# Queue priority of the query-projection jobs in the fused attention and density kernel

A Trainium2 kernel in Tile, reviewed for correctness before it was run.

## The reference

~~~python
import numpy as np
import jax
import jax.numpy as jnp
def _softmax(x, axis=-1):
    return jax.nn.softmax(x, axis=axis)
def _gelu(x):
    return jax.nn.gelu(x, approximate=True)
def _silu(x):
    return jax.nn.silu(x)
def _sigmoid(x):
    return jax.nn.sigmoid(x)
def _layernorm(x, axis=-1, eps=1e-5):
    m = jnp.mean(x, axis=axis, keepdims=True)
    v = jnp.var(x, axis=axis, keepdims=True)
    return (x - m) / jnp.sqrt(v + eps)
def _scatter_add(tgt, idx, src, axis=0):
    return tgt.at[idx].add(src)
def _segment_sum(src, seg, n):
    return jax.ops.segment_sum(src, seg, n)
kernel_name = 'mk_conv_preact_d2_conv_nchw192_b24503'
def setup_inputs(seed: int = 0):
    np.random.seed(seed)
    _w = jnp.asarray
    def _rec_inputs():
        import jax
        import jax.numpy as jnp
        _gk = jax.random.key(seed)
        x = -0.0001538 + 1 * jax.random.normal(jax.random.fold_in(_gk, 1), (8, 192, 64, 64), jnp.float32)
        return x
    x = _rec_inputs()
    def _L0_conv_setup():
        import jax, jax.numpy as jnp
        import numpy as np
        B, C, H, W = (8, 192, 64, 64)
        RED = 8
        CR = C // RED
        def prelu(x, a):
            return jnp.where(x >= 0, x, a * x)
        def conv1x1(x, w, b):
            return jnp.einsum('bchw,oc->bohw', x, w) + b[None, :, None, None]
        key = jax.random.key(seed)
        ks = jax.random.split(key, 7)
        scale1 = 1.0 / np.sqrt(C)
        return {'x': jax.random.normal(ks[0], (B, C, H, W), dtype=jnp.float32), 'w1': jax.random.uniform(ks[1], (CR, C), jnp.float32, -scale1, scale1), 'b1': jnp.zeros((CR,), jnp.float32), 'a1': jnp.full((1,), 0.25, jnp.float32), 'w2': jax.random.uniform(ks[2], (CR, C), jnp.float32, -scale1, scale1), 'b2': jnp.zeros((CR,), jnp.float32), 'a2': jnp.full((1,), 0.25, jnp.float32), 'wa': jax.random.uniform(ks[3], (C, C), jnp.float32, -scale1, scale1), 'ba': jnp.zeros((C,), jnp.float32), 'aa': jnp.full((1,), 0.25, jnp.float32)}
    _L0_conv_all = _L0_conv_setup()
    _L0_conv_in = {k: v for k, v in _L0_conv_all.items() if k in ('w1', 'b1', 'a1', 'w2', 'b2', 'a2', 'wa', 'ba', 'aa', )}
    del _L0_conv_all
    def _L1_conv_setup():
        import jax, jax.numpy as jnp
        import numpy as np
        CHANNEL = 192
        FILTERS = (1, 3, 3, 3, 1)
        N_LAYERS = 4
        INIT_SCALE = 10.0
        def _logits_cumulative(logits, ms, bs, fs):
            for i in range(N_LAYERS):
                logits = jnp.einsum('cij,cjn->cin', jax.nn.softplus(ms[i]), logits) + bs[i]
                if i < N_LAYERS - 1:
                    logits = logits + jnp.tanh(fs[i]) * jnp.tanh(logits)
            return logits
        key = jax.random.key(seed)
        keys = jax.random.split(key, 16)
        x = jax.random.normal(keys[0], (16, CHANNEL, 64, 64), dtype=jnp.float32)
        scale = INIT_SCALE ** (1.0 / N_LAYERS)
        inp = {'x': x}
        for i in range(N_LAYERS):
            f_in, f_out = (FILTERS[i], FILTERS[i + 1])
            init = float(np.log(np.expm1(1.0 / scale / f_out)))
            inp[f'm{i}'] = jnp.full((CHANNEL, f_out, f_in), init, dtype=jnp.float32)
            inp[f'b{i}'] = jax.random.uniform(keys[1 + i], (CHANNEL, f_out, 1), minval=-0.5, maxval=0.5, dtype=jnp.float32)
            if i < N_LAYERS - 1:
                inp[f'f{i}'] = jnp.zeros((CHANNEL, f_out, 1), dtype=jnp.float32)
        return inp
    _L1_conv_all = _L1_conv_setup()
    _L1_conv_in = {k: v for k, v in _L1_conv_all.items() if k in ('m0', 'm1', 'm2', 'm3', 'b0', 'b1', 'b2', 'b3', 'f0', 'f1', 'f2', )}
    del _L1_conv_all
    return {
        "x": x,
        "L0_conv_w1": _L0_conv_in["w1"],
        "L0_conv_b1": _L0_conv_in["b1"],
        "L0_conv_a1": _L0_conv_in["a1"],
        "L0_conv_w2": _L0_conv_in["w2"],
        "L0_conv_b2": _L0_conv_in["b2"],
        "L0_conv_a2": _L0_conv_in["a2"],
        "L0_conv_wa": _L0_conv_in["wa"],
        "L0_conv_ba": _L0_conv_in["ba"],
        "L0_conv_aa": _L0_conv_in["aa"],
        "L1_conv_m0": _L1_conv_in["m0"],
        "L1_conv_m1": _L1_conv_in["m1"],
        "L1_conv_m2": _L1_conv_in["m2"],
        "L1_conv_m3": _L1_conv_in["m3"],
        "L1_conv_b0": _L1_conv_in["b0"],
        "L1_conv_b1": _L1_conv_in["b1"],
        "L1_conv_b2": _L1_conv_in["b2"],
        "L1_conv_b3": _L1_conv_in["b3"],
        "L1_conv_f0": _L1_conv_in["f0"],
        "L1_conv_f1": _L1_conv_in["f1"],
        "L1_conv_f2": _L1_conv_in["f2"],
    }
def reference(x, L0_conv_w1, L0_conv_b1, L0_conv_a1, L0_conv_w2, L0_conv_b2, L0_conv_a2, L0_conv_wa, L0_conv_ba, L0_conv_aa, L1_conv_m0, L1_conv_m1, L1_conv_m2, L1_conv_m3, L1_conv_b0, L1_conv_b1, L1_conv_b2, L1_conv_b3, L1_conv_f0, L1_conv_f1, L1_conv_f2):
    import jax
    import jax.numpy as jnp
    def _L0_conv_ref(x, w1, b1, a1, w2, b2, a2, wa, ba, aa):
        import jax, jax.numpy as jnp
        import numpy as np
        B, C, H, W = (8, 192, 64, 64)
        RED = 8
        CR = C // RED
        def prelu(x, a):
            return jnp.where(x >= 0, x, a * x)
        def conv1x1(x, w, b):
            return jnp.einsum('bchw,oc->bohw', x, w) + b[None, :, None, None]
        b, c, h, w = x.shape
        hw = h * w
        q = prelu(conv1x1(x, w1, b1), a1)
        k = prelu(conv1x1(x, w2, b2), a2)
        v = prelu(conv1x1(x, wa, ba), aa)
        q = q.reshape(b, -1, hw).transpose(0, 2, 1)
        k = k.reshape(b, -1, hw)
        score = jax.nn.softmax(jnp.einsum('bnc,bcm->bnm', q, k), axis=2)
        v = v.reshape(b, c, hw).transpose(0, 2, 1)
        out = jnp.einsum('bnm,bmc->bnc', score, v)
        return out.transpose(0, 2, 1).reshape(b, c, h, w)
    def _L1_conv_ref(x, m0, m1, m2, m3, b0, b1, b2, b3, f0, f1, f2):
        import jax, jax.numpy as jnp
        import numpy as np
        CHANNEL = 192
        FILTERS = (1, 3, 3, 3, 1)
        N_LAYERS = 4
        INIT_SCALE = 10.0
        def _logits_cumulative(logits, ms, bs, fs):
            for i in range(N_LAYERS):
                logits = jnp.einsum('cij,cjn->cin', jax.nn.softplus(ms[i]), logits) + bs[i]
                if i < N_LAYERS - 1:
                    logits = logits + jnp.tanh(fs[i]) * jnp.tanh(logits)
            return logits
        ms = (m0, m1, m2, m3)
        bs = (b0, b1, b2, b3)
        fs = (f0, f1, f2)
        B, C, H, W = x.shape
        xr = jnp.transpose(x, (1, 0, 2, 3)).reshape(C, 1, -1)
        lower = _logits_cumulative(xr - 0.5, ms, bs, fs)
        upper = _logits_cumulative(xr + 0.5, ms, bs, fs)
        sign = jax.lax.stop_gradient(-jnp.sign(lower + upper))
        likelihood = jnp.abs(jax.nn.sigmoid(sign * upper) - jax.nn.sigmoid(sign * lower))
        likelihood = jnp.maximum(likelihood, 1e-06)
        likelihood = likelihood.reshape(C, B, H, W)
        return jnp.transpose(likelihood, (1, 0, 2, 3))
    def _gn(v, G=32, eps=1e-5):
        B_, C_, H_, W_ = v.shape
        g = v.reshape(B_, G, C_ // G, H_, W_)
        m = jnp.mean(g, axis=(2, 3, 4), keepdims=True)
        s = jnp.var(g, axis=(2, 3, 4), keepdims=True)
        return ((g - m) / jnp.sqrt(s + eps)).reshape(v.shape)
    def _ln_c(v, eps=1e-6):
        m = jnp.mean(v, axis=1, keepdims=True)
        s = jnp.var(v, axis=1, keepdims=True)
        return (v - m) / jnp.sqrt(s + eps)
    def _ln_t(v, eps=1e-5):
        m = jnp.mean(v, axis=-1, keepdims=True)
        s = jnp.var(v, axis=-1, keepdims=True)
        return (v - m) / jnp.sqrt(s + eps)
    def _to_tokens(v):
        B_, C_, H_, W_ = v.shape
        return v.reshape(B_, C_, H_ * W_).transpose(0, 2, 1)
    def _from_tokens(t, like):
        B_, C_, H_, W_ = like.shape
        return t.transpose(0, 2, 1).reshape(B_, C_, H_, W_)
    x = x + _L0_conv_ref(_gn(x), L0_conv_w1, L0_conv_b1, L0_conv_a1, L0_conv_w2, L0_conv_b2, L0_conv_a2, L0_conv_wa, L0_conv_ba, L0_conv_aa)
    x = x + _L1_conv_ref(_gn(x), L1_conv_m0, L1_conv_m1, L1_conv_m2, L1_conv_m3, L1_conv_b0, L1_conv_b1, L1_conv_b2, L1_conv_b3, L1_conv_f0, L1_conv_f1, L1_conv_f2)
    return x
_drawn_inputs = setup_inputs
def setup_inputs(seed=0):
    import zlib
    import numpy as np
    out = dict(_drawn_inputs(seed))
    spreads = {'L0_conv_b1': (0.0, 2.0),
     'L0_conv_b2': (0.0, 2.0),
     'L0_conv_ba': (0.0, 0.1),
     'L1_conv_m0': (-1.5790714025497437, 0.6),
     'L1_conv_m1': (-1.5790714025497437, 0.6),
     'L1_conv_m2': (-1.5790714025497437, 0.6),
     'L1_conv_m3': (-0.2813340127468109, 0.6),
     'L1_conv_f0': (0.0, 2.0),
     'L1_conv_f1': (0.0, 2.0),
     'L1_conv_f2': (0.0, 2.0)}
    factors = {'L1_conv_b0': 200.0, 'L1_conv_b1': 176.301, 'L1_conv_b2': 200.0, 'L1_conv_b3': 196.094}
    for name, (base, spread) in spreads.items():
        noise = np.random.default_rng([zlib.crc32(name.encode()), seed]).standard_normal(out[name].shape)
        drawn = base * np.exp(spread * noise) if base else spread * noise
        out[name] = jnp.asarray(drawn.astype(out[name].dtype))
    for name, factor in factors.items():
        out[name] = (out[name] * factor).astype(out[name].dtype)
    return out
~~~

## The kernel before

This version read memory that it had not written, or went out of bounds:

~~~text
RuntimeError: Attempt to read data for sbuf tensor q_0_3_2152 (id: 236) accessed memory that's potentially conflicting with
  - q_0_1_763 (line 446, id: 114)
~~~

~~~python
from collections import deque
from contextlib import ExitStack
import concourse.bass as bass
import concourse.tile as tile
from concourse import mybir
from concourse.masks import make_identity
from concourse._compat import with_exitstack
F32 = mybir.dt.float32
AF = mybir.ActivationFunctionType
ALU = mybir.AluOpType
AX = mybir.AxisListType
PSUM = bass.MemoryType.PSUM
@with_exitstack
def kernel_body(
    ctx: ExitStack,
    tc: tile.TileContext,
    x: bass.AP,
    w1t: bass.AP,
    b1: bass.AP,
    a1: bass.AP,
    w2t: bass.AP,
    b2: bass.AP,
    a2: bass.AP,
    wat: bass.AP,
    ba: bass.AP,
    aa: bass.AP,
    m0: bass.AP,
    m1: bass.AP,
    m2: bass.AP,
    m3: bass.AP,
    c0: bass.AP,
    c1: bass.AP,
    c2: bass.AP,
    c3: bass.AP,
    f0: bass.AP,
    f1: bass.AP,
    f2: bass.AP,
    out: bass.AP,
):
    nc = tc.nc
    B, C, H, W = x.shape
    N = H * W
    CR = w1t.shape[1]
    F = 512
    NB = N // F
    NC = NB // 2
    R = C // 3
    STEPS = 16
    IMG = NB * STEPS
    LEAD = STEPS + 6
    last = B * IMG
    xv = x.rearrange("b (r g) y z -> b r g (y z)", g=3)
    ov = out.rearrange("b (r g) y z -> b r g (y z)", g=3)
    const = ctx.enter_context(tc.tile_pool(name="const", bufs=1))
    xpool = ctx.enter_context(tc.tile_pool(name="xpool", bufs=3))
    xin = ctx.enter_context(tc.tile_pool(name="xin", bufs=2))
    vpool = ctx.enter_context(tc.tile_pool(name="vpool", bufs=1))
    fold = ctx.enter_context(tc.tile_pool(name="fold", bufs=1))
    kpool = ctx.enter_context(tc.tile_pool(name="kpool", bufs=2))
    work = ctx.enter_context(tc.tile_pool(name="work", bufs=1))
    small = ctx.enter_context(tc.tile_pool(name="small", bufs=2))
    dens = ctx.enter_context(tc.tile_pool(name="dens", bufs=1))
    ps_sc = ctx.enter_context(tc.tile_pool(name="ps_sc", bufs=1, space=PSUM))
    ps_mx = ctx.enter_context(tc.tile_pool(name="ps_mx", bufs=1, space=PSUM))
    ps_b = ctx.enter_context(tc.tile_pool(name="ps_b", bufs=1, space=PSUM))
    turns = []
    for i in range(2):
        turn = ps_b.tile([128, 2, F], F32, tag=f"b{i}", name=f"b{i}")
        turns.append(turn)
    ctx.enter_context(tc.manual_schedule())
    def load(t, b, c):
        for s in range(2):
            at = s * N // 2 + c * F
            nc.sync.dma_start(out=t[R * s : R * s + R], in_=xv[b, :, :, at : at + F])
    xi = {}
    free = {"xi": 2, "xc": 3}
    def visit(b, c, what):
        free["xi"] -= 1
        t = xin.tile([128, 3, F], F32, tag="xi", name=f"xi_{what}_{b}_{c}")
        load(t, b, c)
        xi[what, b, c] = t
    def leave(b, c, what):
        free["xi"] += 1
        xi.pop((what, b, c))
    visit(0, 0, "st")
    visit(0, 1, "st")
    ident = const.tile([128, 128], F32, name="ident")
    make_identity(nc, ident)
    gavg = const.tile([128, 128], F32, name="gavg")
    gq = gavg.rearrange("p (s a b) -> p s a b", s=2, b=2)
    idq = ident.rearrange("p (s a b) -> p s a b", s=2, b=2)
    gs = const.tile([128, R // 2], F32, name="gs")
    nc.vector.tensor_tensor(gs, idq[:, 0, :, 0], idq[:, 0, :, 1], ALU.add)
    nc.vector.tensor_tensor(gs, gs, idq[:, 1, :, 0], ALU.add)
    nc.vector.tensor_tensor(gs, gs, idq[:, 1, :, 1], ALU.add)
    nc.vector.tensor_scalar(gs, gs, 0.25, None, ALU.mult)
    for s in range(2):
        for i in range(2):
            nc.vector.tensor_copy(gq[:, s, :, i], gs)
    slope = const.tile([128, 3], F32, name="slope")
    for i, a in enumerate((a1, a2, aa)):
        nc.scalar.dma_start(out=slope[:, i : i + 1], in_=a.partition_broadcast(128))
    nslope = const.tile([128, 3], F32, name="nslope")
    nc.vector.tensor_scalar(nslope, slope, -1.0, None, ALU.mult)
    w1r = const.tile([128, 3, 128], F32, name="w1r")
    w2r = const.tile([128, 3, 128], F32, name="w2r")
    wa_sb = const.tile([128, 3, C], F32, name="wa_sb")
    bq = const.tile([128, 2], F32, name="bq")
    bk = const.tile([128, 2], F32, name="bk")
    ba_row = const.tile([128, C], F32, name="ba_row")
    one_row = const.tile([128, 128], F32, name="one_row")
    for t in (w1r, w2r, bq, ba_row, one_row):
        nc.vector.memset(t, 0.0)
    nc.vector.memset(one_row[0:1], 1.0)
    nc.vector.memset(one_row[R : R + 1], 1.0)
    nc.vector.tensor_reduce(out=bk[:, 0:1], in_=ident[:, CR::32], axis=AX.X, op=ALU.add)
    for k in range(4):
        nc.scalar.dma_start(out=bq[32 * k : 32 * k + CR, 0:1], in_=b1.unsqueeze(1))
        nc.scalar.dma_start(out=bk[32 * k : 32 * k + CR, 0:1], in_=b2.unsqueeze(1))
    for t in (bq, bk):
        nc.vector.tensor_scalar(t[:, 1:2], t[:, 0:1], -1.0, None, ALU.mult)
    bufs = []
    for i in range(17):
        buf = dens.tile([128, 2 * F], F32, tag=f"d{i}", name=f"d{i}")
        bufs.append(buf)
    st = bufs[0]
    s1 = st[:, 0 : 3 * CR].rearrange("p (g o) -> p g o", g=3)
    s2 = st[:, 3 * CR : 6 * CR].rearrange("p (g o) -> p g o", g=3)
    sa = st[:, 6 * CR : 6 * CR + 3 * C].rearrange("p (g o) -> p g o", g=3)
    sb = st[:, 6 * CR + 3 * C : 6 * CR + 4 * C]
    for s in range(2):
        p = slice(R * s, R * s + R)
        nc.scalar.dma_start(out=s1[p], in_=w1t.rearrange("(r g) o -> r g o", g=3))
        nc.scalar.dma_start(out=s2[p], in_=w2t.rearrange("(r g) o -> r g o", g=3))
        nc.scalar.dma_start(out=sa[p], in_=wat.rearrange("(r g) o -> r g o", g=3))
        nc.scalar.dma_start(out=sb[R * s : R * s + 1], in_=ba.unsqueeze(0))
    for k in range(4):
        at = slice(32 * k, 32 * k + CR)
        nc.vector.tensor_copy(w1r[:, :, at], s1)
        p = slice(R * (k % 2), R * (k % 2) + R)
        nc.vector.tensor_copy(w2r[p, :, at], s2[p])
    for g in range(3):
        nc.vector.tensor_copy(
            wa_sb[:, g, :].rearrange("p (h r) -> p h r", h=3),
            sa[:, g, :].rearrange("p (r h) -> p h r", h=3),
        )
    for s in range(2):
        p = slice(R * s, R * s + 1)
        nc.vector.tensor_copy(
            ba_row[p].rearrange("p (h r) -> p h r", h=3),
            sb[p].rearrange("p (r h) -> p h r", h=3),
        )
    negmax = const.tile([128, 4, 128], F32, name="negmax")
    nc.gpsimd.memset(negmax, 0.0)
    mm = const.tile([128, 3, 24], F32, name="mm")
    cb = const.tile([128, 3, 10], F32, name="cb")
    ff = const.tile([128, 3, 9], F32, name="ff")
    for src, dst, at, n in (
        (m0, mm, 0, 3), (m1, mm, 3, 9), (m2, mm, 12, 9), (m3, mm, 21, 3),
        (c0, cb, 0, 3), (c1, cb, 3, 3), (c2, cb, 6, 3), (c3, cb, 9, 1),
        (f0, ff, 0, 3), (f1, ff, 3, 3), (f2, ff, 6, 3),
    ):
        for s in range(2):
            nc.scalar.dma_start(
                out=dst[R * s : R * s + R, :, at : at + n],
                in_=src.rearrange("(r g) i j -> r g (i j)", g=3),
            )
    wsp = const.tile([128, 3, 24], F32, name="wsp")
    tf = const.tile([128, 3, 9], F32, name="tf")
    la = const.tile([128, 3, 3], F32, name="la")
    lb = const.tile([128, 3, 3], F32, name="lb")
    lc = const.tile([128, 3, 9], F32, name="lc")
    sp = bufs[1][:, 0:432].rearrange("p (a g n) -> p a g n", a=6, g=3)
    e = sp[:, 0]
    nc.vector.scalar_tensor_tensor(e, mm, -1.0, mm, ALU.mult, ALU.max)
    nc.scalar.activation(e, e, AF.Exp, scale=-1.0)
    d = sp[:, 1]
    nc.vector.tensor_scalar(d, e, 2.0, None, ALU.add)
    nc.vector.reciprocal(d, d)
    s = sp[:, 2]
    nc.vector.tensor_tensor(s, e, d, ALU.mult)
    z = sp[:, 3]
    nc.vector.tensor_tensor(z, s, s, ALU.mult)
    p = sp[:, 4]
    nc.vector.tensor_scalar(p, z, 1.0 / 15.0, None, ALU.mult)
    for k in (13.0, 11.0, 9.0, 7.0, 5.0, 3.0):
        nc.vector.scalar_tensor_tensor(p, p, 1.0 / k, z, ALU.add, ALU.mult)
    nc.vector.scalar_tensor_tensor(p, p, 1.0, s, ALU.add, ALU.mult)
    nc.vector.tensor_scalar(d, mm, 0.0, None, ALU.max)
    nc.vector.scalar_tensor_tensor(wsp, p, 2.0, d, ALU.mult, ALU.add)
    nc.scalar.activation(tf, ff, AF.Tanh)
    q = sp[:, 5, :, 0:3]
    nc.vector.tensor_copy(lb, cb[:, :, 3:6])
    for j in range(3):
        w1j = wsp[:, :, 3 + j : 12 : 3]
        nc.vector.tensor_tensor(
            lc[:, :, j::3], w1j, tf[:, :, j : j + 1].to_broadcast([128, 3, 3]), ALU.mult
        )
        nc.vector.tensor_tensor(
            q, w1j, cb[:, :, j : j + 1].to_broadcast([128, 3, 3]), ALU.mult
        )
        nc.vector.tensor_tensor(lb, lb, q, ALU.add)
        dst = q if j else la
        nc.vector.tensor_tensor(
            dst, w1j, wsp[:, :, j : j + 1].to_broadcast([128, 3, 3]), ALU.mult
        )
        if j:
            nc.vector.tensor_tensor(la, la, q, ALU.add)
    wx = const.tile([128, 3, 2, 3], F32, name="wx")
    bx = const.tile([128, 2, 3, 2, 3], F32, name="bx")
    nc.vector.tensor_copy(wx[:, :, 0, :], wsp[:, :, 0:3])
    nc.vector.tensor_copy(wx[:, :, 1, :], la)
    for i, k in enumerate((-0.5, 0.5)):
        nc.vector.scalar_tensor_tensor(
            bx[:, i, :, 0, :], wsp[:, :, 0:3], k, cb[:, :, 0:3], ALU.mult, ALU.add
        )
        nc.vector.scalar_tensor_tensor(bx[:, i, :, 1, :], la, k, lb, ALU.mult, ALU.add)
    due = {}
    now = [0]
    def at(t, fn, cost=0.0, act=0.0, pe=0.0):
        due.setdefault(max(t, now[0]), []).append((fn, cost, act, pe))
    credit = {"DVE": 0.0, "ACT": 0.0}
    units = deque()
    jobs = deque()
    guest = [0]
    stream = [False]
    loads = deque()
    def job(parts, first=False):
        hold = max(p[0] + p[5] for p in parts)
        (jobs.appendleft if first else jobs.append)((hold, parts))
    def misc():
        return turns[(now[0] // STEPS + 1) % 2]
    def request(kind, fn):
        loads.append((kind, fn))
    def run_due(t):
        todo = due.get(t, [])
        i = 0
        while i < len(todo):
            fn, cost, act, pe = todo[i]
            fn()
            credit["DVE"] += pe - cost
            credit["ACT"] += pe - act
            i += 1
        due.pop(t, None)
    def work_off(t, rate):
        now[0] = t
        run_due(t)
        while jobs and guest[0] <= t:
            hold, parts = jobs[0]
            p = t % STEPS
            if stream[0] and (p < 4 or p + hold > STEPS - 1):
                break
            jobs.popleft()
            guest[0] = t + hold
            for k, fn, cost, act, pe, _ in parts:
                at(t + k, fn, cost, act, pe)
            run_due(t)
        held = set()
        for kind, fn in list(loads):
            if free[kind] > 0 and kind not in held:
                loads.remove((kind, fn))
                fn()
            else:
                held.add(kind)
        density_step(t, rate)
    stats = {}
    norms = {}
    def norm_stat(key, k, src):
        if key not in stats:
            stats[key] = small.tile(
                [128, 24, 6], F32, tag="st", bufs=3, name=f"st_{key[0]}_{key[1]}"
            )
        nc.vector.bn_stats(stats[key][:, k, :], src)
    def norm_end(key, n, t, then=None):
        nm = f"{key[0]}_{key[1]}"
        cell = {}
        def first():
            mv = cell["mv"] = small.tile([128, 2], F32, tag="mv", name=f"mv_{nm}")
            nc.vector.bn_aggr(mv, stats.pop(key)[:, 0:n, :])
        def mean():
            pm = cell["pm"] = misc()
            nc.tensor.matmul(pm[:, 0, 0:2], lhsT=gavg, rhs=cell["mv"], start=True, stop=True)
        def second():
            mv, pm = cell["mv"], cell["pm"]
            res = cell["res"] = small.tile([128, 2], F32, tag="nrm", bufs=4, name=f"nrm_{nm}")
            nc.vector.tensor_copy(res, pm[:, 0, 0:2])
            dv = cell["dv"] = small.tile([128, 2], F32, tag="dv", name=f"dv_{nm}")
            nc.vector.tensor_tensor(dv[:, 0:1], mv[:, 0:1], res[:, 0:1], ALU.subtract)
            nc.vector.tensor_tensor(dv[:, 0:1], dv[:, 0:1], dv[:, 0:1], ALU.mult)
            nc.vector.tensor_copy(dv[:, 1:2], dv[:, 0:1])
        def variance():
            pm = cell["pm"]
            nc.tensor.matmul(pm[:, 1, 0:2], lhsT=gavg, rhs=cell["dv"], start=True, stop=True)
        def third():
            res, pm = cell["res"], cell["pm"]
            ve = cell["ve"] = small.tile([128, 1], F32, tag="ve", name=f"ve_{nm}")
            nc.vector.tensor_tensor(ve, res[:, 1:2], pm[:, 1, 0:1], ALU.add)
            nc.vector.tensor_scalar(ve, ve, 1e-5, None, ALU.add)
            at(now[0] + 1, root, 0.0, 2.8)
            at(now[0] + 2, fourth, 1.5)
        def root():
            sq = cell["sq"] = small.tile([128, 1], F32, tag="sq", name=f"sq_{nm}")
            nc.scalar.activation(sq, cell["ve"], AF.Sqrt)
        def fourth():
            res, ve, sq = cell["res"], cell["ve"], cell["sq"]
            rq = small.tile([128, 1], F32, tag="rq", name=f"rq_{nm}")
            nc.vector.reciprocal(rq, sq)
            nc.vector.tensor_tensor(rq, rq, ve, ALU.mult)
            nc.vector.tensor_tensor(rq, rq, sq, ALU.add)
            nc.vector.tensor_scalar(rq, rq, 0.5, None, ALU.mult)
            nc.vector.reciprocal(res[:, 1:2], rq)
            norms[key] = res
            if key[1] == 1:
                nmr = small.tile([128, 1], F32, tag="nmr", name=f"nmr_{nm}")
                nc.vector.scalar_tensor_tensor(
                    nmr, res[:, 0:1], -1.0, res[:, 1:2], ALU.mult, ALU.mult
                )
                wn = small.tile([128, 3, 2, 3], F32, tag="wn", name=f"wn_{nm}")
                nc.vector.tensor_scalar(wn, wx, res[:, 1:2], None, ALU.mult)
                bn = small.tile([128, 2, 3, 2, 3], F32, tag="bn", name=f"bn_{nm}")
                for i in range(2):
                    nc.vector.scalar_tensor_tensor(
                        bn[:, i].rearrange("p a b c -> p (a b c)"),
                        wx.rearrange("p a b c -> p (a b c)"), nmr,
                        bx[:, i].rearrange("p a b c -> p (a b c)"), ALU.mult, ALU.add,
                    )
                norms[key] = wn, bn
            if then:
                then()
        def begin():
            job([
                (0, mean, 0.0, 0.0, 0.4, 0), (1, second, 0.8, 0.0, 0.0, 0),
                (2, variance, 0.0, 0.0, 0.4, 0), (3, third, 0.4, 0.0, 0.0, 1),
            ])
        at(t, first, 0.4)
        at(t + 1, begin)
    wf = {}
    def weights(b, then):
        res = norms[b, 0]
        cell = {}
        def scale():
            for k, src, n in (("q", w1r, 2), ("k", w2r, 1), ("v", wa_sb, 1)):
                d = wf[k, b] = fold.tile(
                    [128, 3, src.shape[2]], F32, tag=f"w{k}", bufs=n, name=f"w{k}_{b}"
                )
                nc.scalar.activation(d, src, AF.Copy, scale=res[:, 1:2])
            mb = cell["mb"] = fold.tile([128, 128], F32, tag="mb", name=f"mb_{b}")
            nc.vector.tensor_copy(mb, res[:, 0:1].to_broadcast([128, 128]))
        def products():
            pf = cell["pf"] = misc()
            p = slice(0, R)
            for g in range(3):
                nc.tensor.matmul(
                    pf[:, 0, 0:2], lhsT=wf["q", b][p, g, :], rhs=res[p, 0:2],
                    start=g == 0, stop=g == 2,
                )
            for g in range(3):
                nc.tensor.matmul(
                    pf[:, 0, 2:4], lhsT=wf["k", b][:, g, :], rhs=res[:, 0:2],
                    start=g == 0, stop=g == 2,
                )
            for g in range(3):
                nc.tensor.matmul(
                    pf[:, 1, 0:C], lhsT=cell["mb"][p], rhs=wf["v", b][p, g, :],
                    start=g == 0, stop=g == 2,
                )
        def offsets():
            pf = cell["pf"]
            for k, src, at_, n in (("bq", bq, 0, 2), ("bk", bk, 2, 1)):
                d = wf[k, b] = fold.tile([128, 2], F32, tag=k, bufs=n, name=f"{k}_{b}")
                nc.vector.tensor_tensor(
                    d[:, 0:1], src[:, 0:1], pf[:, 0, at_ : at_ + 1], ALU.subtract
                )
                nc.vector.tensor_scalar(d[:, 1:2], d[:, 0:1], -1.0, None, ALU.mult)
            d = wf["ba", b] = fold.tile([128, C], F32, tag="ba", name=f"ba_{b}")
            nc.vector.tensor_tensor(d, ba_row, pf[:, 1, 0:C], ALU.subtract)
            then()
        at(now[0] + 1, scale, 0.3, 2.0)
        at(now[0] + 3, lambda: job([
            (0, products, 0.0, 0.0, 2.0, 0), (1, offsets, 1.0, 0.0, 0.0, 1),
        ]))
    kt = {}
    vt = {}
    vtiles = []
    for i in range(NC + 2):
        v = vpool.tile([128, 2, 4, C + 1], F32, tag=f"v{i}", name=f"v{i}")
        nc.gpsimd.memset(v[:, :, :, C : C + 1], 1.0)
        vtiles.append(v)
    qt = {}
    def prelu(dst, src, nm, bias, nslope):
        n = 1
        for k in src.shape[1:]:
            n *= k
        parts = []
        def first():
            for i in range(2):
                u = work.tile([128, 768], F32, tag=f"pr{i}", name=f"pr{i}_{nm}")
                parts.append(u)
            for u, sign, k in zip(parts, (1.0, -1.0), (0, 1)):
                u = u[bias[1], 0:n] if bias else u[:, 0:n]
                if len(src.shape) == 3:
                    u = u.rearrange("p (a n) -> p a n", a=src.shape[1])
                if bias:
                    nc.scalar.activation(
                        u, src, AF.Relu, bias=bias[0][bias[1], k : k + 1], scale=sign
                    )
                else:
                    nc.scalar.activation(u, src, AF.Relu, scale=sign)
        def last():
            for i, d in enumerate(dst):
                m = n // len(dst)
                a, c_ = (
                    u[bias[1] if bias else slice(0, 128), m * i : m * i + m] for u in parts
                )
                if len(d.shape) == 3:
                    a, c_ = (u.rearrange("p (a n) -> p a n", a=d.shape[1]) for u in (a, c_))
                nc.vector.scalar_tensor_tensor(d, c_, nslope, a, ALU.mult, ALU.add)
        return first, last
    def keys(b, c, what, done=None):
        t = xi[what, b, c]
        cell = {}
        def begin():
            if b not in kt:
                kt[b] = kpool.tile([128, N // 4], F32, tag="k", name=f"k_{b}")
            pk = misc()
            for g in range(3):
                nc.tensor.matmul(
                    pk[:, 0, :], lhsT=wf["k", b][:, g, :], rhs=t[:, g, :], start=g == 0, stop=g == 2
                )
            p = slice(64 * (c % 2), 64 * (c % 2) + 64)
            u = (c // 2) * F
            cell["first"], cell["last"] = prelu(
                [kt[b][p, u : u + F]], pk[p, 0, :], f"k_{b}_{c}", (wf["bk", b], p), nslope[p, 1:2]
            )
            if done:
                done()
        job([
            (0, begin, 0.0, 0.0, 2.6, 0), (1, lambda: cell["first"](), 0.0, 1.4, 0.0, 0),
            (2, lambda: cell["last"](), 0.75, 0.0, 0.0, -1),
        ])
    def queries(b, c, what, done=None):
        t = xi[what, b, c]
        every = slice(0, 128)
        cell = {}
        def begin():
            q = qt[b, c] = work.tile([128, 2, F], F32, tag="q", bufs=2, name=f"q_{b}_{c}")
            pq = cell["pq"] = misc()
            for g in range(3):
                for s in range(2):
                    p = slice(R * s, R * s + R)
                    nc.tensor.matmul(
                        pq[:, s, :], lhsT=wf["q", b][p, g, :], rhs=t[p, g, :],
                        start=g == 0, stop=g == 2,
                    )
            for s in range(2):
                half(s)
            if done:
                done()
        def half(s):
            cell[s] = prelu(
                [qt[b, c][:, s, :]], cell["pq"][:, s, :], f"q_{b}_{c}_{s}", (wf["bq", b], every),
                nslope[:, 0:1],
            )
        job([
            (0, begin, 0.0, 0.0, 2.6, 0), (1, lambda: cell[0][0](), 0.0, 1.4, 0.0, 0),
            (2, lambda: cell[0][1](), 0.75, 0.0, 0.0, 0),
            (2, lambda: cell[1][0](), 0.0, 1.4, 0.0, 0),
            (3, lambda: cell[1][1](), 0.75, 0.0, 0.0, -1),
        ])
    def values(b, c, i, what, done=None):
        t = xi[what, b, c]
        cell = {}
        def begin():
            v = vt[b, c] = vtiles[(NC * b + c) % len(vtiles)]
            pv = misc()
            for j in range(2):
                k = 2 * i + j
                for g in range(4):
                    for s in range(2):
                        p = slice(R * s, R * s + R)
                        nc.tensor.matmul(
                            pv[:, s, j * C : j * C + C],
                            lhsT=t[p, g, k * 128 : k * 128 + 128] if g < 3 else one_row[p],
                            rhs=wf["v", b][p, g, :] if g < 3 else wf["ba", b][p],
                            start=g == 0, stop=g == 3,
                        )
            cell["first"], cell["last"] = prelu(
                [v[:, s, 2 * i : 2 * i + 2, 0:C] for s in range(2)],
                pv[:, :, 0 : 2 * C], f"v_{b}_{c}_{i}", None, nslope[:, 2:3],
            )
            if done:
                done()
        job([
            (0, begin, 0.0, 0.0, 2.8, 0), (1, lambda: cell["first"](), 0.0, 1.62, 0.0, 0),
            (2, lambda: cell["last"](), 1.2, 0.0, 0.0, -1),
        ])
    rowmax = {}
    def tile_of(q, n, j):
        a = (n % 2) * 256 + (j % 2) * 128
        return q[:, j // 2, a : a + 128]
    def max_step(m):
        b, n, i = m // IMG, m % IMG // STEPS, m % STEPS
        if b >= B:
            return
        if i == 0:
            rowmax[b, n] = small.tile([128, 4, 4], F32, tag="rm", bufs=3, name=f"rm_{b}_{n}")
        j, k = divmod(i, 4)
        sc = ps_mx.tile([128, 2, F], F32, tag="mx", name=f"mx_{b}_{n}_{i}")
        for s in range(2):
            g = 2 * (k % 2) + s
            r = slice(32 * g, 32 * g + CR)
            u = (k // 2) * F
            nc.tensor.matmul(
                sc[:, s, :], lhsT=tile_of(qt[b, n // 2], n, j)[r], rhs=kt[b][r, u : u + F],
                start=True, stop=True,
            )
        nc.vector.tensor_reduce(
            out=rowmax[b, n][:, j, k : k + 1], in_=sc, axis=AX.XY, op=ALU.max
        )
        if i == STEPS - 1:
            max_end(b, n)
    def max_end(b, n):
        rm = small.tile([128, 4], F32, tag="rn", name=f"rn_{b}_{n}")
        nm = negmax
        cell = {}
        def collect():
            nc.vector.tensor_reduce(
                out=rm, in_=rowmax.pop((b, n)), axis=AX.X, op=ALU.max, negate=True
            )
            nc.vector.tensor_copy(nm[:, :, CR::32], rm.unsqueeze(2).to_broadcast([128, 4, 4]))
        def turn():
            pt = cell["pt"] = misc()
            for t in range(4):
                nc.tensor.transpose(pt[:, 0, t * 128 : (t + 1) * 128], nm[:, t, :], ident)
        def add():
            u = (n % 2) * 256
            q = qt[b, n // 2][:, :, u : u + 256]
            nc.vector.tensor_tensor(
                q, q, cell["pt"][:, 0, :].rearrange("p (s t) -> p s t", s=2), ALU.add
            )
        def begin():
            job([(0, turn, 0.0, 0.0, 0.8, 0), (1, add, 0.7, 0.0, 0.0, 1)], first=True)
        at(now[0], collect, 0.4)
        at(now[0] + 1, begin)
    ex = {}
    acc = {}
    xc = {}
    loaded = {}
    def scores(t):
        b, n, p = t // IMG, t % IMG // STEPS, t % STEPS
        sc = ps_sc.tile([128, 2, F], F32, tag="sc", name=f"sc_{b}_{n}_{p}")
        e = ex[t] = work.tile([128, 2, F], F32, tag="e", bufs=2, name=f"e_{b}_{n}_{p}")
        u = (n % 2) * 256
        for s in range(2):
            g = 2 * (p % 2) + s
            r = slice(32 * g, 32 * g + CR + 1)
            k = (p // 2) * 128
            nc.tensor.matmul(
                sc[:, s, :], lhsT=kt[b][r, k : k + 128], rhs=qt[b, n // 2][r, :, u : u + 256],
                start=True, stop=True,
            )
        return lambda: nc.scalar.activation(e, sc, AF.Exp)
    def attend(t):
        b, n, p = t // IMG, t % IMG // STEPS, t % STEPS
        if p == 0:
            acc[b, n] = turns[(b * NB + n) % 2].rearrange("p a (j c) -> p (a j) c", j=2)
        a, e = acc[b, n], ex.pop(t)
        v = vt[b, 2 * (p // 8) + p % 2]
        for s in range(2):
            for j in range(4):
                nc.tensor.matmul(
                    a[:, j, 0 : C + 1], lhsT=e[:, s, j * 128 : j * 128 + 128],
                    rhs=v[:, s, p // 2 % 4, :],
                    start=p == 0 and s == 0 and j % 2 == 0, stop=p == STEPS - 1 and s == 1,
                    skip_group_check=True,
                )
        if p == STEPS - 1:
            finish(b, n, t)
    def finish(b, n, t):
        a = acc.pop((b, n))
        rc = small.tile([128, 4], F32, tag="rc", name=f"rc_{b}_{n}")
        o = [
            work.tile([128, 3, 2, R], F32, tag=f"o{k}", name=f"o{k}_{b}_{n}") for k in range(2)
        ]
        cell = {}
        def invert():
            nc.vector.reciprocal(rc, a[:, :, C])
        def evacuate(k):
            for j in (k, k + 2):
                nc.scalar.activation(
                    o[k][:, :, j // 2, :], a[:, j, 0:C].rearrange("p (g r) -> p g r", g=3),
                    AF.Copy, scale=rc[:, j : j + 1],
                )
        def turn():
            po = cell["po"] = misc().rearrange("p a (j c) -> p (a j) c", j=2)
            for k in range(2):
                for g in range(3):
                    nc.tensor.transpose(
                        po[:, g, k * 128 : k * 128 + 128],
                        o[k][:, g].rearrange("p s r -> p (s r)"), ident,
                    )
        u = slice((n % 4) * 256, (n % 4) * 256 + 256)
        def residual():
            xcc = xc[b, n // 4]
            nc.vector.tensor_tensor(xcc[:, :, u], xcc[:, :, u], cell["po"][:, 0:3, :], ALU.add)
            at(now[0] + 1, stat, 1.3)
        def stat():
            for g in range(3):
                norm_stat((b, 1), 3 * n + g, xc[b, n // 4][:, g, u])
            if n == NB - 1:
                norm_end((b, 1), 3 * NB, now[0] + 1, lambda: density(b))
        def begin():
            if now[0] >= loaded.get((b, n // 4), 2 * last):
                job([(0, turn, 0.0, 0.0, 1.3, 0), (1, residual, 1.0, 0.0, 0.0, 1)], first=True)
            else:
                at(now[0] + 1, begin)
        at(t + 1, invert, 0.2)
        for k in range(2):
            at(t + 2 + k, lambda k=k: evacuate(k), 0.0, 0.85)
        at(t + 5, begin)
    ACT_RATE = 2.9
    COST = {"DVE": 1.22, "ACT": 1.23, "TANH": 1.05}
    zs = {}
    class Unit:
        def __init__(self, b, c, g, s):
            self.key = b, c, g, s
            self.at = {}
            self.buf = {}
            self.todo = {"DVE": deque(), "ACT": deque()}
            self.left = {"l": 6, "t": 9, "z": 1}
            self.held = {"l": 0, "t": 0, "z": 0}
            add = self.add
            for i in range(3):
                add("ACT", ("t", 0, i), [], self.tanh0, makes="t")
                add("ACT", ("l", 1, i), [], self.linear, makes="l")
            for i in range(3):
                for j in range(3):
                    add(
                        "DVE", ("mix", i, j), [("t", 0, j), ("l", 1, i)], self.mix,
                        frees=("t", 0, j) if i == 2 else None,
                    )
                add("ACT", ("t", 1, i), [("mix", i, 2)], self.tanh, makes="t")
            for i in range(3):
                add("DVE", ("gate", 1, i), [("t", 1, i)], self.gate, frees=("t", 1, i))
            for i in range(3):
                add("ACT", ("l", 2, i), [("gate", 1, 0)], self.scaled, makes="l")
                for j in (1, 2):
                    add("DVE", ("add", 2, i, j), [("gate", 1, j), ("l", 2, i)], self.more)
                add("ACT", ("t", 2, i), [("add", 2, i, 2)], self.tanh, makes="t")
            for i in range(3):
                add("DVE", ("gate", 2, i), [("t", 2, i)], self.gate, frees=("t", 2, i))
            add("ACT", ("l", 3, 0), [("gate", 2, 0)], self.scaled, makes="z")
            for j in (1, 2):
                add("DVE", ("add", 3, 0, j), [("gate", 2, j), ("l", 3, 0)], self.more)
        def add(self, eng, name, after, fn, makes=None, frees=None):
            self.todo[eng].append((name, after, fn, makes, frees))
        def name(self, k):
            return "_".join(str(i) for i in (*k, *self.key))
        def take(self, k, kind):
            self.left[kind] -= 1
            self.held[kind] += 1
            self.buf[k] = bufs.pop(0)
            if kind == "z":
                zs[self.key] = self.buf[k]
        def give(self, k):
            self.held[k[0]] -= 1
            bufs.append(self.buf[k])
        def src(self):
            b, c, g, s = self.key
            return xc[b, c][:, g, :]
        def tanh0(self, k):
            b, c, g, s = self.key
            wn, bn = norms[b, 1]
            i = k[2]
            nc.scalar.activation(
                self.buf[k], self.src(), AF.Tanh, bias=bn[:, s, g, 0, i : i + 1],
                scale=wn[:, g, 0, i : i + 1],
            )
        def linear(self, k):
            b, c, g, s = self.key
            wn, bn = norms[b, 1]
            i = k[2]
            nc.scalar.activation(
                self.buf[k], self.src(), AF.Identity, bias=bn[:, s, g, 1, i : i + 1],
                scale=wn[:, g, 1, i : i + 1],
            )
        def tanh(self, k):
            nc.scalar.activation(self.buf[k], self.buf["l", k[1], k[2]], AF.Tanh)
        def scaled(self, k):
            g = self.key[2]
            n, i = k[1], k[2]
            w = 3 + 9 * (n - 1) + 3 * i
            nc.scalar.activation(
                self.buf[k], self.buf["l", n - 1, 0], AF.Identity,
                bias=cb[:, g, 3 * n + i : 3 * n + i + 1], scale=wsp[:, g, w : w + 1],
            )
        def stt(self, dst, src, factor):
            nc.vector.scalar_tensor_tensor(dst, src, factor, dst, ALU.mult, ALU.add)
        def mix(self, k):
            g, i, j = self.key[2], k[1], k[2]
            self.stt(self.buf["l", 1, i], self.buf["t", 0, j], lc[:, g, 3 * i + j : 3 * i + j + 1])
        def gate(self, k):
            g, n, i = self.key[2], k[1], k[2]
            f = 3 * n + i
            self.stt(self.buf["l", n, i], self.buf["t", n, i], tf[:, g, f : f + 1])
        def more(self, k):
            g, n, i, j = self.key[2], *k[1:]
            w = 3 + 9 * (n - 1) + 3 * i + j
            self.stt(self.buf["l", n, i], self.buf["l", n - 1, j], wsp[:, g, w : w + 1])
            if (n, i, j) == (2, 2, 2):
                for q in range(3):
                    self.give(("l", 1, q))
            if (n, j) == (3, 2):
                for q in range(3):
                    self.give(("l", 2, q))
                b, c, g, s = self.key
                if s == 1:
                    ending(b, c, g)
        def need(self):
            most = dict(self.left, t=max(0, min(self.left["t"], 1 - self.held["t"])))
            return sum(most.values())
        def step(self, eng, t, older):
            todo = self.todo[eng]
            while todo and credit[eng] > 0:
                name, after, fn, makes, frees = todo[0]
                if any(self.at.get(a, t) >= t for a in after if eng == "ACT" or a[0] in "lt"):
                    return
                if makes and len(bufs) <= sum(u.need() for u in older) + len(endings):
                    return
                todo.popleft()
                if makes:
                    self.take(name, makes)
                fn(name)
                self.at[name] = t
                if frees:
                    self.give(frees)
                credit[eng] -= COST["TANH" if name[0] == "t" and name[1] else eng]
    def density_step(t, rate):
        credit["DVE"] = min(credit["DVE"] + rate, 2 * rate)
        act = ACT_RATE if t < last else rate
        credit["ACT"] = min(credit["ACT"] + act, act)
        for eng in ("ACT", "DVE"):
            for n in range(min(3, len(units))):
                units[n].step(eng, t, list(units)[:n])
        while units and not units[0].todo["DVE"]:
            units.popleft()
    def density(b):
        for c in range(2):
            for g in range(3):
                for s in range(2):
                    units.append(Unit(b, c, g, s))
    endings = []
    def ending(b, c, g):
        z = [zs.pop((b, c, g, i)) for i in range(2)]
        cell = {}
        def total():
            if not bufs:
                at(now[0] + 1, total)
                return
            endings.pop()
            t = now[0]
            s = cell["s"] = bufs.pop(0)
            nc.gpsimd.tensor_tensor(s, z[0], z[1], ALU.add)
            at(t + 2, signs, 0.0, 1.1)
            at(t + 4, sigmoids, 0.0, 4.7)
            at(t + 6, size, 0.0, 1.1)
            at(t + 7, store, 1.3)
        def signs():
            s = cell["s"]
            nc.scalar.activation(s, s, AF.Sign, scale=-1.0)
            for i in range(2):
                nc.gpsimd.tensor_tensor(z[i], z[i], s, ALU.mult)
            bufs.append(s)
        def sigmoids():
            for i in range(2):
                nc.scalar.activation(z[i], z[i], AF.Sigmoid)
            nc.gpsimd.tensor_tensor(z[0], z[1], z[0], ALU.subtract)
            bufs.append(z[1])
        def size():
            nc.scalar.activation(z[0], z[0], AF.Abs)
        def store():
            x_ = xc[b, c][:, g, :]
            nc.vector.scalar_tensor_tensor(x_, z[0], 1e-6, x_, ALU.max, ALU.add)
            bufs.append(z[0])
            for i in range(2):
                k = i * N // 2 + c * 2 * F
                nc.sync.dma_start(
                    out=ov[b, :, g, k : k + 2 * F], in_=x_[R * i : R * i + R]
                )
            if g == 2:
                xc.pop((b, c))
                free["xc"] += 1
        endings.append(0)
        at(now[0] + 1, total)
    def look(b, c, t, then):
        def begin():
            visit(b, c, "st")
            for g in range(3):
                at(now[0] + 3 + 2 * g, lambda g=g: stat(g), 0.7)
        def stat(g):
            norm_stat((b, 0), 3 * c + g, xi["st", b, c][:, g, :])
            if g == 2:
                leave(b, c, "st")
                then()
        at(t, lambda: request("xi", begin))
    def use(b, c, what, t, k, q, v):
        left = [k + q + 2 * v]
        def done():
            left[0] -= 1
            if not left[0]:
                leave(b, c, what)
        def begin():
            visit(b, c, what)
            at(now[0] + 4, work)
        def work():
            if k:
                keys(b, c, what, done)
            if q:
                queries(b, c, what, done)
            if v:
                for i in range(2):
                    values(b, c, i, what, done)
        at(t, lambda: request("xi", begin))
    def prepare(b, t):
        seen = []
        def then():
            seen.append(0)
            if len(seen) == NC:
                norm_end((b, 0), 3 * NC, now[0] + 1, lambda: weights(b, normed))
        def normed():
            for c in range(NC):
                use(b, c, "kv", max(now[0], t + 56 + 12 * c), 1, 0, c < 2)
            use(b, 0, "q", t + 97, 0, 1, 0)
        for c in range(NC):
            look(b, c, t + 4 + 12 * c, then)
        for c in (2, 3):
            use(b, c, "v", t + 112 + 6 * (c - 2), 0, 0, 1)
    def within(b, t):
        for c in range(1, NC):
            use(b, c, "q", t + 32 * (c - 1), 0, 1, 0)
        for c in range(2):
            def fetch(c=c):
                free["xc"] -= 1
                t = xpool.tile([128, 3, 2, F], F32, tag="xc", name=f"xc_{b}_{c}")
                for i in range(2):
                    load(t[:, :, i, :], b, 2 * c + i)
                xc[b, c] = t.rearrange("p g a n -> p g (a n)")
                loaded[b, c] = now[0] + 4
            at(t + 64 * c + 6, lambda fetch=fetch: request("xc", fetch))
    for c in range(NC):
        if c >= 2:
            visit(0, c, "st")
        for g in range(3):
            norm_stat((0, 0), 3 * c + g, xi["st", 0, c][:, g, :])
        leave(0, c, "st")
    def settle():
        while jobs or any(k <= now[0] + 8 for k in due):
            work_off(now[0], 0.0)
            now[0] += 1
    norm_end((0, 0), 3 * NC, 0, lambda: weights(0, lambda: None))
    settle()
    for c in range(NC):
        use(0, c, "kv", now[0], 1, c == 0, 1)
        settle()
    for m in range(LEAD):
        max_step(m)
        settle()
    assert not due and not loads
    now[0] = 0
    guest[0] = 0
    stream[0] = True
    RATE = 4.1
    scores(0)()
    for t in range(last):
        b = t // IMG
        if t % IMG == 0:
            within(b, t)
            if b + 1 < B:
                prepare(b + 1, t)
        now[0] = t
        run = scores(t + 1) if t + 1 < last else None
        max_step(t + LEAD)
        if run:
            run()
        attend(t)
        work_off(t, RATE - 1.215)
    t = last
    while due or units or jobs or loads:
        work_off(t, RATE)
        t += 1
def kernel(**inputs):
    import numpy as _np
    import concourse.bacc as _bacc
    import concourse.tile as _tile
    from concourse import mybir as _mybir
    from concourse.bass_utils import run_bass_kernel_spmd as _run
    given = [
        ("x", inputs["x"]),
        ("w1t", inputs["L0_conv_w1"].T),
        ("b1", inputs["L0_conv_b1"]),
        ("a1", inputs["L0_conv_a1"]),
        ("w2t", inputs["L0_conv_w2"].T),
        ("b2", inputs["L0_conv_b2"]),
        ("a2", inputs["L0_conv_a2"]),
        ("wat", inputs["L0_conv_wa"].T),
        ("ba", inputs["L0_conv_ba"]),
        ("aa", inputs["L0_conv_aa"]),
    ]
    for name in ("m0", "m1", "m2", "m3", "b0", "b1", "b2", "b3", "f0", "f1", "f2"):
        given.append((f"den_{name}", inputs[f"L1_conv_{name}"]))
    nc = _bacc.Bacc("TRN2", target_bir_lowering=False, num_devices=1)
    arrays, args = {}, []
    for name, a in given:
        a = _np.ascontiguousarray(a)
        arrays[f"in_{name}_dram"] = a
        args.append(nc.dram_tensor(f"in_{name}_dram", a.shape, _mybir.dt.from_np(a.dtype), kind="ExternalInput").ap())
    shape, dtype = (inputs["x"].shape, "float32")
    dt = _mybir.dt.from_np(_np.dtype(dtype))
    args.append(nc.dram_tensor("out_0_dram", shape, dt, kind="ExternalOutput").ap())
    with _tile.TileContext(nc) as tc:
        kernel_body(tc, *args)
    r = _run(nc, [arrays], core_ids=[0])
    return r.results[0]["out_0_dram"]
~~~

## The change

PE guest jobs share the idle PSUM turn with attention, and they leave one queue in order. The query projection for the next pair of rounds has a deadline, because `max_step` reads `q` 21 steps ahead of the scores. The change puts each `queries` job at the front of the queue, so that pending weight folding, keys or values cannot delay it. The `q` tile is then written before its first reader is issued.

~~~diff
--- before.py
+++ after.py
@@ -465,9 +465,9 @@
             (0, begin, 0.0, 0.0, 2.6, 0), (1, lambda: cell[0][0](), 0.0, 1.4, 0.0, 0),
             (2, lambda: cell[0][1](), 0.75, 0.0, 0.0, 0),
             (2, lambda: cell[1][0](), 0.0, 1.4, 0.0, 0),
             (3, lambda: cell[1][1](), 0.75, 0.0, 0.0, -1),
-        ])
+        ], first=True)
     def values(b, c, i, what, done=None):
         t = xi[what, b, c]
         cell = {}
         def begin():
~~~

## The check

The check is the build for the chip, then a run in the instruction-level simulator with its race detector on. The run must end, and the outputs must be finite and agree with the reference within bounds. The ways it can end:

A. it passes
B. a data race: two accesses to the same memory (SBUF, PSUM or DRAM) that nothing orders, a PSUM bank conflict among them
C. a semaphore race: a wait that different increments can meet, or an increment or clear that is not ordered with a wait and can change what the wait sees
D. deadlock or hang: instructions wait on each other for ever, whether the build finds the cycle, the simulator stops, or the run times out
E. NaN or inf turns up in an output or on the way
F. wrong values: finite, but they differ from the reference by more than the check allows
G. a read of memory that was never written or still holds another tile's data, or an access out of bounds
H. the build refuses the kernel: no space, an operand or instruction that the hardware rules do not allow, or a check of the builder such as low-precision accumulation
I. the chip stops the program with an error

## The review, before the run

The schedule constants are NB=8, NC=4, STEPS=16, IMG=128 and LEAD=22. A job may start only at p=4 or later and with `p + hold` at most 15.

**The reported fault.** `max_step` first reads q_0_3 at t = 96-22 = 74, before `work_off(74)`. Image 1's norm job runs at 54-57, so its weights job (hold 2) arrives at t=62. There p=14 and 14+2 > 15, so it waits until 68. The old order at 68 was finish 68, weights 70, queries 72, with the first write of `q` at 74, too late. The new order is queries 68, finish 70, weights 72, with `q` written at 70 and 71. This fault is closed.

**Other `q` deadlines.** q_0_1 is written at 6 and 7 and read at 10. q_0_2 is written at 38 and 39 and read at 42. q_1_0 starts at 102, is written at 104 and 105, and is read at 106. With bufs=2, the old tile's last score reads come at iterations 30, 62, 94 and 126, before each overwrite. Safe.

**Keys and values, first period.** `normed` moves to 73. Keys for c=0..3 start at 77, 87, 92 and 104; the last write is at 106 and its first reader is at 109. The values that reuse v0 and v1 are written from 120, after the last reads at 118 and 119. Safe.

**Max insertion.** The `max_end` job is queued at p=10 and must start by p=13. Queries start at p=4 to 6, so they do not displace it. Safe.

**PSUM turns and `pr0`/`pr1`.** Jobs use the turn opposite to `acc`. A previous job's `last` stands before the next job's `first` in the due list. Safe.

**Finish and the density start (least trusted).** At t=132 both finish(0,7) and queries(1,1) arrive. finish.begin is first in `due[132]`, so the new `appendleft` places queries ahead of it.

- Before the change, finish ran at 132, `stat` at 134, and the norm job was queued at 136 (p=8, 8+4=12). It started at once, and `density(0)` began at 141.
- Now finish runs at 134, `stat` at 136, and the norm job is queued at 138 together with `max_end`, which goes in front. At 140, 12+4 = 16 > 15, so the norm job waits for the next window. finish(1,0) takes 148, the norm job starts at 150, and `density(0)` begins at 155.

Those 14 steps matter because `free["xc"]` is 3. The tiles (0,0), (0,1) and (1,0) hold all three. The request for (1,1) at 198 must wait until all six c=0 units of image 0 have stored.

finish(1,4) polls from 212 with `if now[0] >= loaded.get(...)`. Its transposes must be issued by 221 (p=13), because finish(1,5) evacuates into `o0` and `o1` at 225 and 226, and `work` has bufs=1. That needs the fetch by 217, so the final `more` of the sixth unit must come by 209, since the store is eight steps later.

Six units need 6 x 23 x 1.22 = 168 DVE credit. From 156 to 209 the supply is at most 5.77 + 53 x 2.885 = 158.7. Due events take about 7 more net: looks, stats, norm, max, residuals and stores. DVE work done ahead on later units also counts against it. The sixth unit ends around 215-220, and (1,1) is usable only near 230.

So the write of `o0_1_5` on ACT precedes, in program order, the PE transposes that read `o0_1_4` in the same single slot. The slot's release waits for those transposes. On PE they stand behind `attend` matmuls, which need Exp instructions queued on ACT behind the blocked evacuation. That is a cycle under `manual_schedule`, and the builder should find it.

With the old start at 141 the supply by 209 was about 190, enough to meet the deadline.

Shapes, dtypes and numerics are untouched. The startup order queries, keys, values is harmless.

Chances: A 0.10, B 0.02, C 0.01, D 0.71, E 0.01, F 0.03, G 0.08, H 0.03, I 0.01.

Forecast: D

## The result

The version deadlocked.

~~~text
DeadlockException: Deadlock detected!
Tile o0_1_5_5819 (needed by I-5866, InstActivation from kernel.py::590) is waiting for a slot of tag 'o0' of pool 'work' (bufs=1); all of that tag's slots are held by o0_1_4_5353.
Tile sc_1_6_4_5905 (needed by I-5907, InstMatmult from kernel.py::558) is waiting for a slot of tag 'sc' of pool 'ps_sc' (bufs=1); all of that tag's slots are held by sc_1_6_3_5874.
Tile xi_v_2_2_6256 (needed by I-6257, InstDMACopy from kernel.py::74) is waiting for a slot of tag 'xi' of pool 'xin' (bufs=2); all of that tag's slots are held by xi_kv_2_3_5748, xi_q_2_0_5868.
If the tiles on a line above must be live at the same time, raise bufs= for their tag or give some of them another tag.
  line 920, in kernel: with _tile.TileContext(nc) as tc:
~~~

## The repair

A later version passed the same check. Against the failing version:

~~~diff
--- before.py
+++ after.py
@@ -221,13 +221,14 @@
         due.setdefault(max(t, now[0]), []).append((fn, cost, act, pe))
     credit = {"DVE": 0.0, "ACT": 0.0}
     units = deque()
-    jobs = deque()
+    jobs = []
     guest = [0]
     stream = [False]
     loads = deque()
-    def job(parts, first=False):
+    def job(parts, rank=3):
         hold = max(p[0] + p[5] for p in parts)
-        (jobs.appendleft if first else jobs.append)((hold, parts))
+        jobs.append((rank, hold, parts))
+        jobs.sort(key=lambda j: j[0])
     def misc():
         return turns[(now[0] // STEPS + 1) % 2]
     def request(kind, fn):
@@ -246,11 +247,15 @@
         now[0] = t
         run_due(t)
         while jobs and guest[0] <= t:
-            hold, parts = jobs[0]
             p = t % STEPS
-            if stream[0] and (p < 4 or p + hold > STEPS - 1):
+            fits = [
+                k for k, (_, hold, _) in enumerate(jobs)
+                if not stream[0] or (p >= 4 and p + hold < STEPS)
+            ]
+            if not fits:
                 break
-            jobs.popleft()
+            _, hold, parts = jobs[fits[0]]
+            del jobs[fits[0]]
             guest[0] = t + hold
             for k, fn, cost, act, pe, _ in parts:
                 at(t + k, fn, cost, act, pe)
@@ -331,7 +336,7 @@
             job([
                 (0, mean, 0.0, 0.0, 0.4, 0), (1, second, 0.8, 0.0, 0.0, 0),
                 (2, variance, 0.0, 0.0, 0.4, 0), (3, third, 0.4, 0.0, 0.0, 1),
-            ])
+            ], 1 if key[1] else 3)
         at(t, first, 0.4)
         at(t + 1, begin)
     wf = {}
@@ -466,7 +471,7 @@
             (2, lambda: cell[0][1](), 0.75, 0.0, 0.0, 0),
             (2, lambda: cell[1][0](), 0.0, 1.4, 0.0, 0),
             (3, lambda: cell[1][1](), 0.75, 0.0, 0.0, -1),
-        ], first=True)
+        ], 2)
     def values(b, c, i, what, done=None):
         t = xi[what, b, c]
         cell = {}
@@ -539,7 +544,7 @@
                 q, q, cell["pt"][:, 0, :].rearrange("p (s t) -> p s t", s=2), ALU.add
             )
         def begin():
-            job([(0, turn, 0.0, 0.0, 0.8, 0), (1, add, 0.7, 0.0, 0.0, 1)], first=True)
+            job([(0, turn, 0.0, 0.0, 0.8, 0), (1, add, 0.7, 0.0, 0.0, 1)], 0)
         at(now[0], collect, 0.4)
         at(now[0] + 1, begin)
     ex = {}
@@ -611,7 +616,7 @@
                 norm_end((b, 1), 3 * NB, now[0] + 1, lambda: density(b))
         def begin():
             if now[0] >= loaded.get((b, n // 4), 2 * last):
-                job([(0, turn, 0.0, 0.0, 1.3, 0), (1, residual, 1.0, 0.0, 0.0, 1)], first=True)
+                job([(0, turn, 0.0, 0.0, 1.3, 0), (1, residual, 1.0, 0.0, 0.0, 1)], 1)
             else:
                 at(now[0] + 1, begin)
         at(t + 1, invert, 0.2)
@@ -869,7 +874,7 @@
     now[0] = 0
     guest[0] = 0
     stream[0] = True
-    RATE = 4.1
+    RATE = 4.15
     scores(0)()
     for t in range(last):
         b = t // IMG
~~~

## Which parts matter

Each of these was run through the same check:

- only the part of the repair at lines 249 to 334 (from `hold, parts = jobs[0]`) of the failing version: was refused by the build ("ValueError: not enough values to unpack (expected 3, got 2) /   line 925, in kernel: kernel_body(tc, *args) /   line 865, in kernel_body: settle()")
- only the part of the repair at lines 469 to 469 (from `], first=True)`) of the failing version: deadlocked, as before
- only the part of the repair at lines 542 to 542 (from `job([(0, turn, 0.0, 0.0, 0.8, 0), (1, add, 0.7, 0.0, 0.0, 1)], first=T`) of the failing version: passed the check
- only the part of the repair at lines 614 to 872 (from `job([(0, turn, 0.0, 0.0, 1.3, 0), (1, residual, 1.0, 0.0, 0.0, 1)], fi`) of the failing version: deadlocked, as before

## Why

**The line.** `], first=True)` in `queries` puts each query job at the head of `jobs`. `max_end` and `finish` already use the head, so the latest of the three to arrive wins. The jobs for the second norm are appended behind them.

**Order at the start of image 1, counted in steps of `t`.**
- At 132, `finish(0,7)`'s `begin` is first in `due[132]` and `queries(1,1)` comes after it. The second `appendleft` lands in front, so queries start at 132 and finish at 134.
- `stat` moves to 136, so the norm job is queued at 138, the step at which `max_end(1,1)` also queues. `max_end` goes in front and takes 138.
- At 140, p=12 and the norm job's hold is 4. The test `p + hold > STEPS - 1` stops it.
- `finish(1,0)` takes 148, the norm job starts at 150, and `density(0)` is called at 155. With finish ahead of queries, the norm job would start at 136 and density at 141.

**From late density to the message.** All three `xc` tiles are taken, so the load of `xc[1,1]` waits for image 0's c=0 stores. `finish(1,4)` polls from 212 for that load.

Meanwhile `finish(1,5)`'s `evacuate(0)` is issued at 225 and writes `o0_1_5`. The tag `o0` has one slot, held by `o0_1_4`. On ACT, the Exp that reads `sc_1_6_3` (iteration 226) stands behind that evacuation. On PE, the matmul for `sc_1_6_4` (iteration 227) waits for that Exp to release the `sc` slot.

`o0_1_4` is released by `finish(1,4)`'s transposes. PE is stopped at `sc_1_6_4` with `o0_1_4` still held, so those transposes come later in PE's order. ACT therefore waits for PE and PE for ACT. The line about `xi_v_2_2` fits a consequence: the readers of its holders come later on PE.

**What the runs decide.** In the failing version `job`'s second argument is still the flag `first`.
- The part at 469 passes 2, which is true, so nothing changes. It deadlocked.
- The part at 614 to 872 passes 1, also true, so its only effect is `RATE = 4.15`. It deadlocked, so the rate alone is no cure. The part at 542 passed without it.
- The part at 542 passes 0, which is false, so `max_end` is appended. By count the norm job then starts at 138 and density at 143. It passed, which supports the late norm job as the cause.
- The part at 249 to 334 broke on tuple sizes and shows nothing about its own effect.

**The full repair.** There the same 0 means the opposite: `max_end` ranks first. Finish has rank 1, queries 2, and weights, keys and values 3. By count, finish runs at 132, queries at 134, norm at 136 and `max_end` at 140. At 68 queries still precede weights, so the earlier read of `q_0_3` stays closed. This removes the cause; it does not silence the check.

**Not settled.** The line-542 change alone is not a repair to copy. By count it pushes `max_end(1,1)` to 150, although `scores(144)` is issued at iteration 143 and should read the shifted `q`. That run passed, so either the error stayed within bounds or the count misses something. The exact step at which `xc[1,1]` arrives is not printed. Whether `fits`, the norm's rank or the new rate is needed inside the full repair was not run.

## On a chip

The builder refuses the kernel, so nothing reaches a chip. If the same order and waits were emitted, ACT and PE would hang: the Trainium skill's page "PSUM — Partial Sum Buffer" says that ScalarE's queue is strict FIFO and that matmuls start and complete in program order, so neither engine could pass its blocked instruction.

## The review in hindsight

The forecast D was right, and so was the place. The deciding step was putting `finish(0,7)` and `queries(1,1)` into `due[132]` in order, seeing "the new `appendleft` places queries ahead of it", and following the norm job to "12+4 = 16 > 15". It then carried the late `density(0)` through the three `xc` tiles to the single slot of `o0`, where the tool found `o0_1_5` and `o0_1_4`.

One link was true but was not the first stop. The review says the transposes "stand behind `attend` matmuls, which need Exp instructions queued on ACT". The tool names a scores matmul: the main loop calls `scores(t + 1)` before `attend(t)`, and `ps_sc` has `bufs=1`, so PE stops there first. "The sixth unit ends around 215-220" is an estimate that no tool line confirms, though the deadlock fits it.

## What to carry to other kernels

When a job gets a higher priority in a hand-ordered queue, list every other job that already enters at the head and recount each one's start, not only the start of the job being helped. A delay of two steps can make a longer job miss its window and cost most of a period, here 14 of 16 steps. Follow that delay to any single-buffer tile whose release depends on a polled condition. When part of a repair is run alone, check what its arguments mean to the old function: here 0 meant the back of the queue in one version and the front in the other.
